# A change to a kernel

A Trainium2 kernel in raw Bass. Each change is traced through the code before it is run; then its result is given, and at the end why.

## The inputs

The reference program's inputs, by name, type and shape:

~~~text
x: float32 [8, 56, 128]
ctx_512: float32 [8, 1500, 64]
L0_attn_Wq: float32 [128, 128]
L0_attn_bq: float32 [128]
L0_attn_Wk: float32 [128, 128]
L0_attn_bk: float32 [128]
L0_attn_Wv: float32 [128, 128]
L0_attn_bv: float32 [128]
L0_attn_Wo: float32 [128, 128]
L0_attn_bo: float32 [128]
L0_xattn_ln1_g: float32 [128]
L0_xattn_ln1_b: float32 [128]
L0_xattn_ln2_g: float32 [128]
L0_xattn_ln2_b: float32 [128]
L0_xattn_a1_wq: float32 [16, 128, 32]
L0_xattn_a1_wk: float32 [16, 128, 32]
L0_xattn_a1_wv: float32 [16, 128, 32]
L0_xattn_a1_li1_w: float32 [512, 128]
L0_xattn_a1_li1_b: float32 [128]
L0_xattn_a1_lnx_g: float32 [128]
L0_xattn_a1_lnx_b: float32 [128]
L0_xattn_a1_lny_g: float32 [128]
L0_xattn_a1_lny_b: float32 [128]
L0_xattn_a1_ln3_g: float32 [128]
L0_xattn_a1_ln3_b: float32 [128]
L0_xattn_a1_li2_w: float32 [128, 512]
L0_xattn_a1_li2_b: float32 [512]
L0_xattn_a1_li3_w: float32 [512, 128]
L0_xattn_a1_li3_b: float32 [128]
L0_xattn_a2_wq: float32 [16, 128, 32]
L0_xattn_a2_wk: float32 [16, 64, 32]
L0_xattn_a2_wv: float32 [16, 64, 32]
L0_xattn_a2_li1_w: float32 [512, 128]
L0_xattn_a2_li1_b: float32 [128]
L0_xattn_a2_lnx_g: float32 [128]
L0_xattn_a2_lnx_b: float32 [128]
L0_xattn_a2_lny_g: float32 [64]
L0_xattn_a2_lny_b: float32 [64]
L0_xattn_a2_ln3_g: float32 [128]
L0_xattn_a2_ln3_b: float32 [128]
L0_xattn_a2_li2_w: float32 [128, 512]
L0_xattn_a2_li2_b: float32 [512]
L0_xattn_a2_li3_w: float32 [512, 128]
L0_xattn_a2_li3_b: float32 [128]
L0_ffn_weight: float32 [128, 128]
L0_ffn_bias: float32 [128]
L1_attn_conv_w: float32 [128, 4]
L1_attn_gate_w: float32 [128, 128]
L1_attn_gate_b: float32 [128]
L1_attn_mlp_up_w: float32 [512, 128]
L1_attn_mlp_up_b: float32 [512]
L1_attn_mlp_down_w: float32 [128, 512]
L1_attn_mlp_down_b: float32 [128]
L1_attn_state_in_w: float32 [512, 128]
L1_attn_state_out_w: float32 [128, 512]
L1_attn_state_decay_logit: float32 [4]
L1_attn_read_bits_w: float32 [18, 128]
L1_attn_write_bits_w: float32 [18, 128]
L1_attn_qkey_w: float32 [32, 128]
L1_attn_wkey_w: float32 [32, 128]
L1_attn_value_w: float32 [32, 128]
L1_attn_mem_out_w: float32 [128, 32]
L1_attn_write_gate_w: float32 [1, 128]
L1_attn_write_gate_b: float32 [1]
L1_attn_gate_long_w: float32 [1, 128]
L1_attn_gate_long_b: float32 [1]
L1_attn_gate_mem_w: float32 [1, 128]
L1_attn_gate_mem_b: float32 [1]
L1_xattn_Wq: float32 [128, 128]
L1_xattn_bq: float32 [128]
L1_xattn_Wk: float32 [64, 128]
L1_xattn_bk: float32 [128]
L1_xattn_Wv: float32 [64, 128]
L1_xattn_bv: float32 [128]
L1_xattn_Wo: float32 [128, 128]
L1_xattn_bo: float32 [128]
L1_ffn_gate_weight: float32 [8, 128]
L1_ffn_w_gate: float32 [8, 64, 128]
L1_ffn_w_up: float32 [8, 64, 128]
L1_ffn_w_down: float32 [8, 128, 64]
L1_ffn_ws_gate: float32 [128, 128]
L1_ffn_ws_up: float32 [128, 128]
L1_ffn_ws_down: float32 [128, 128]
~~~

## The kernel

This version passes the check below. Parts that the changes do not touch are left out, as marked.

~~~python
import itertools
from contextlib import ExitStack
import concourse.bass as bass
from concourse import mybir
F32 = mybir.dt.float32
BF16 = mybir.dt.bfloat16
I32 = mybir.dt.int32
ALU = mybir.AluOpType
ACT = mybir.ActivationFunctionType
X_AXIS = mybir.AxisListType.X
XY_AXES = mybir.AxisListType.XY
BATCH, SEQ, DM, CTX, CD = 8, 56, 128, 1500, 64
N = BATCH * SEQ
NP = N + 8
HEADS, TILES = 16, 4
PAIRS = BATCH // 2
CHUNKS, CP = 12, 125
ROWT = HEADS * SEQ // 128
TBLK, TB = 3, 500
HALF = N
FP6_MAX = 7.5
RING = 4
WARM, WARM2 = 6, 8
WARM_A, WARM_B, WARM_C, WARM_D, WARM_F, WARM_G, WARM_H = 8, 8, 6, 6, 70, 16, 10
MAGIC = 1.5 * 2.0 ** 23 / 8
class Signal:
    def __init__(self, sem, products):
        self.sem, self.products, self.made = sem, products, 0
    def done(self, product):
        assert self.products[self.made] == product, (product, self.products[self.made])
        self.made += 1
        return self.sem, 1
    def count(self, product):
        return self.products.index(product) + 1
def build(nc, packs, where, ctx512, out):
    with ExitStack() as ctx:
        def sb(name, shape, dt=F32):
            return ctx.enter_context(nc.sbuf_tensor(name, shape, dt))
        def sem(name):
            return ctx.enter_context(nc.semaphore(name))
        def sig(name, products):
            return Signal(sem(name), products)
        params = {p: sb("w_" + p, list(a.shape)) for p, a in packs.items() if p != "fifth"}
        params["fifth"] = params["third"][:, 0:packs["fifth"].shape[1]]
        def par(name, lo=0, hi=None, rows=128):
            p, at, n = where[name]
            return params[p][0:rows, at + lo:at + (n if hi is None else hi)]
        def col(name, j=0, rows=128):
            return par(name, j, j + 1, rows)
        psum = ctx.enter_context(nc.psum_tensor("psum", [128, 8, 512], F32))
        def bank(b, n=512, rows=128):
            return psum[0:rows, b, 0:n]
# ... lines 53 to 78 left out
        def spare(lo, shape, rows=128):
            n = shape[0] * (shape[1] if len(shape) > 1 else 1)
            v = qmem[0:rows, lo:lo + n]
            return v.rearrange("p (a b) -> p a b", b=shape[1]) if len(shape) > 1 else v
        SCRATCH = 12240
        scratch = sb("scratch", [128, SCRATCH])
        class Region:
            def __init__(self):
                self.at = 0
# ... lines 88 to 102 left out
        R = Region()
        vS = R.take([PAIRS, 1024])
        sc = R.take([2, HEADS * SEQ])
        ex = R.take([2, HEADS * SEQ])
# ... lines 107 to 111 left out
        R = Region()
        CR = {}
# ... lines 114 to 126 left out
        def p_high(slot):
            return CR["p"][0:CP, slot, :].bitcast(BF16).rearrange("p (n two) -> p n two", two=2)[:, :, 1]
        def yT_bank(b):
            return psum[:, b, 0:378].bitcast(BF16).rearrange("p (c t) -> p c t", t=126)
        loaded = {p: sem("loaded_" + p) for p in packs}
        raw_loaded = [sem(f"raw_loaded{g}") for g in range(PAIRS)]
        stored = sem("stored")
        ln_cen, ln_sq, ln_var, ln_log, ln_rstd = (sem("ln_" + n) for n in ("cen", "sq", "var", "log", "rstd"))
        tok_ones = sem("token_ones")
        tok_scaled = sem("token_scaled")
        y_ones = sem("y_ones")
        def y_ones_set(pool, done):
            for i in range(2):
                nc.gpsimd.memset(CR["yb", i][64:65, :], 1.0).then_inc(y_ones, 1)
                pool.wait_ge(y_ones, done + i + 1)
        pads_set = sem("pads_set")
        key_scaled = sem("key_weights_scaled")
        warm_set = sem("warm_set")
        cx_sum, cx_cen, cx_sq, cx_var, cx_log, cx_rstd = (
            sem("ctx_" + n) for n in ("sum", "cen", "sq", "var", "log", "rstd"))
        def keep_warm(n, b=2, constant=None):
            constant = par("mean").bitcast(BF16) if constant is None else constant
            for _ in range(n):
                nc.tensor.matmul(bank(b, 256), constant[:, 0:128], constant, start=True, stop=True)
        def ln_pe(pe, k, x, ready, value):
            pe.wait_ge(ready, value)
            if k == 0:
                pe.wait_ge(loaded["second"], 16)
            if x is not None:
                nc.tensor.matmul(bank(0, N), par("center"), x[:, 0:N], start=True, stop=True).then_inc(ln_cen, 1)
            if k:
                keep_warm(WARM)
            ln_mean(pe, k)
        def ln_mean(pe, k):
            pe.wait_ge(ln_sq, k + 1)
            nc.tensor.matmul(bank(1, N), par("mean"), sq[:, :], start=True, stop=True).then_inc(ln_var, 1)
            if k != 13:
                keep_warm(WARM2)
        centered = [0]
        def tables(name):
            nc.scalar.preload_act_table_set(name)
        LN_EXP = "natural_log_exp_and_others"
        def ln_act(act, k, x=None, ready=None, value=0):
            if x is None:
                centered[0] += 1
                act.wait_ge(ln_cen, centered[0])
            else:
                act.wait_ge(ready, value)
            nc.scalar.activation(sq[:, :], bank(0, N) if x is None else x, ACT.Square).then_inc(ln_sq, 1)
            act.wait_ge(ln_var, k + 1)
            nc.scalar.activation(lv[:, :], bank(1, N), ACT.Ln,
                                 bias=col("eps", 0 if x is None else 1)).then_inc(ln_log, 1)
            act.wait_ge(ln_log, k + 1)
            nc.scalar.activation(rstd[:, :], lv[:, :], ACT.Exp, scale=-0.5).then_inc(ln_rstd, 1)
        pairs = range(PAIRS)
        a0_pe = sig("attn0_pe", [f"q{j}" for j in range(4)] + [f"k{j}" for j in range(4)]
                    + [s for p in range(PAIRS + 1) for s in ([f"v{p}", f"s{p}"] if p < PAIRS else [])
                       + ([f"o{p-1}"] if p else [])] + ["out"])
        a0_act = sig("attn0_act", [f"q{j}" for j in range(4)] + [f"o{p}" for p in pairs])
        a0_dve = sig("attn0_dve", [f"k{j}" for j in range(4)] + [s for p in pairs for s in (f"v{p}", f"s{p}")] + ["sum"])
        ln_a = sig("norms_a_dve", ["x1", "xa", "xn_g", "xn", "yn_g", "yn"])
        a1_pe = sig("self_pe", [f"q{j}" for j in range(4)] + [f"k{j}" for j in range(4)] + [f"v{p}" for p in pairs]
                    + ["s0", "s1"] + [s for p in pairs for s in ([f"s{p+2}"] if p < PAIRS - 2 else [])
                                + ([f"o{p-1}"] if p else []) + [f"t{p}a", f"t{p}b"]] + [f"o{PAIRS-1}"])
        a1_act = sig("self_act", [f"q{j}" for j in range(4)] + [f"v{p}" for p in pairs]
                     + ["e0"] + [s for p in pairs for s in ([f"e{p+1}"] if p < PAIRS - 1 else [])
                                 + ([f"o{p-1}"] if p else []) + [f"t{p}"]]
                     + [f"o{PAIRS-1}"])
        a1_dve = sig("self_dve", [f"k{j}" for j in range(4)] + [f"v{p}" for p in pairs]
                     + ["max0", "sub0"] + [s for p in pairs for s in [f"sum{p}", f"rec{p}"]
                                           + ([f"max{p+1}", f"sub{p+1}"] if p < PAIRS - 1 else []) + [f"p{p}"]])
        a1_pool = sig("self_pool", [f"m{p}" for p in pairs])
        score_banks = psum[:, 2:6, 0:224].rearrange("p r (j t) -> p r j t", t=56)
        def attn0_pe(pe):
# ... lines 201 to 203 left out
            for name in "qk":
                if name == "q":
                    pe.wait_ge(loaded["first"], 16)
                for j in range(4):
                    b = (2, 3, 4, 5)[j] if name == "q" else (6, 7, 0, 1)[j]
                    nc.tensor.matmul(bank(b, N), par(f"w{name}0", 128 * j, 128 * j + 128), xT,
                                     start=True, stop=True).then_inc(*a0_pe.done(f"{name}{j}"))
            for p in range(PAIRS + 1):
                if p < PAIRS:
                    if p == 0:
                        pe.wait_ge(a0_dve.sem, a0_dve.count("k1"))
# ... lines 215 to 253 left out
            keep_warm(20, 7)
            pe.wait_ge(a0_act.sem, a0_act.count(f"o{PAIRS-1}"))
            pe.wait_ge(loaded["second"], 16)
            for j in range(4):
# ... lines 258 to 260 left out
        def attn0_act(act):
            for j in range(4):
                act.wait_ge(a0_pe.sem, a0_pe.count(f"q{j}"))
                nc.scalar.activation(qT[:, j, 0:N], bank(2 + j, N), ACT.Identity,
                                     bias=col("bq0", j)).then_inc(*a0_act.done(f"q{j}"))
            for p in pairs:
                act.wait_ge(a0_pe.sem, a0_pe.count(f"o{p}"))
                for i in range(2):
                    ins = nc.scalar.activation(
                        oT[:, :, 56 * (2 * p + i):56 * (2 * p + i) + 56],
                        bank(i, 224).rearrange("p (j t) -> p j t", t=56), ACT.Copy)
                ins.then_inc(*a0_act.done(f"o{p}"))
# ... lines 273 to 296 left out
        def crows(g):
            return slice(24 * g, 24 * g + 24)
        def bc(ap, n):
            return ap.unsqueeze(len(ap.shape)).to_broadcast(list(ap.shape) + [n])
        def context_sum(dve, g):
            dve.wait_ge(raw_loaded[g], 32)
            nc.vector.tensor_reduce(csum[:, crows(g)], raw[:, crows(g), :], X_AXIS, ALU.add).then_inc(cx_sum, 1)
        def context_center(pool, g):
            pool.wait_ge(cx_sum, g + 1)
            nc.gpsimd.tensor_scalar(csum[:, crows(g)], csum[:, crows(g)], 1.0 / CD, None,
                                    ALU.mult).then_inc(cx_cen, 1)
            pool.wait_ge(cx_cen, 2 * g + 1)
            nc.gpsimd.tensor_tensor(nrm[:, crows(g), :], raw[:, crows(g), :], bc(csum[:, crows(g)], CD),
                                    ALU.subtract).then_inc(cx_cen, 1)
            pool.wait_ge(cx_cen, 2 * g + 2)
        def context_square(act, g):
            act.wait_ge(cx_cen, 2 * g + 2)
            if g:
                act.wait_ge(cx_var, g)
            nc.scalar.activation(csq[:, :, :], nrm[:, crows(g), :], ACT.Square).then_inc(cx_sq, 1)
        def context_var(dve, g):
            dve.wait_ge(cx_sq, g + 1)
            nc.vector.tensor_reduce(cvar[:, crows(g)], csq[:, :, :], X_AXIS, ALU.add).then_inc(cx_var, 1)
        def context_rstd(act):
            act.wait_ge(cx_var, 4)
            nc.scalar.activation(cvar[:, :], cvar[:, :], ACT.Ln, scale=1.0 / CD,
                                 bias=col("eps", 0, CP)).then_inc(cx_log, 1)
            act.wait_ge(cx_log, 1)
            nc.scalar.activation(crstd[:, :], cvar[:, :], ACT.Exp, scale=-0.5).then_inc(cx_rstd, 1)
        def context_pool(pool):
            pool.wait_ge(a0_pe.sem, a0_pe.count(f"o{PAIRS-1}"))
            nc.gpsimd.memset(vS[:, :, :], 0.0).then_inc(pads_set, 1)
            for g in range(4):
                context_center(pool, g)
        def self_pe(pe):
# ... lines 332 to 340 left out
            for p in pairs:
                pe.wait_ge(a1_act.sem, a1_act.count(f"q{p}"))
                for i in range(2):
                    b = 2 * p + i
# ... lines 345 to 349 left out
            def scores(p):
                if p == 0:
                    pe.wait_ge(a1_act.sem, a1_act.count(f"v{PAIRS-1}"))
                    pe.wait_ge(a1_dve.sem, a1_dve.count(f"v{PAIRS-1}"))
                else:
                    keep_warm((0, 16, 24, 6)[p], 7)
# ... lines 356 to 365 left out
            def turned(p):
                keep_warm((6, 30)[p == 3], 7)
                pe.wait_ge(a1_dve.sem, a1_dve.count(f"p{p}"))
                if p:
                    pe.wait_ge(a1_act.sem, a1_act.count(f"t{p-1}"))
                for half in range(2):
                    for m in range(4 * half, 4 * half + 4):
                        mm = nc.tensor.transpose(psum[:, half, 128 * (m % 4):128 * (m % 4) + 128],
                                                 pr_[:, p % 2, 128 * m:128 * m + 128], par("ident"))
                    mm.then_inc(*a1_pe.done(f"t{p}{'ab'[half]}"))
            def outputs(p):
                keep_warm(WARM_D if p < PAIRS - 1 else 16, 7)
                pe.wait_ge(a1_act.sem, a1_act.count(f"t{p}"))
                if p:
                    pe.wait_ge(a1_act.sem, a1_act.count(f"o{p-1}"))
                for h in range(HEADS):
                    j, r = h // 4, h % 4
                    for i in range(2):
                        mm = nc.tensor.matmul(psum[32 * r:32 * r + 32, 6, 112 * j + 56 * i:112 * j + 56 * i + 56],
                                              vS[:, p, 512 * i + 32 * h:512 * i + 32 * h + 32],
                                              aT[:, h // 2, 64 * i:64 * i + 56], start=True, stop=True)
                mm.then_inc(*a1_pe.done(f"o{p}"))
            scores(0)
            scores(1)
            for p in pairs:
                if p < PAIRS - 2:
                    scores(p + 2)
                if p:
                    outputs(p - 1)
                turned(p)
            outputs(PAIRS - 1)
        def value_half(half, p):
            v = vS[64 * half:64 * half + 64, p, :].rearrange("p (x s c) -> p x s c", x=16, s=2)
            return v[:, :, half, :], psum[64 * half:64 * half + 64, 2 + p, :].rearrange("p (x c) -> p x c", x=16)
        def self_act(act):
            for j in range(4):
                act.wait_ge(a1_pe.sem, a1_pe.count(f"q{j}"))
                nc.scalar.activation(qT[:, j, 0:N], bank(2 + j, N), ACT.Copy,
                                     scale=32.0 ** -0.5).then_inc(*a1_act.done(f"q{j}"))
            act.wait_ge(pads_set, 3)
            for p in pairs:
                act.wait_ge(a1_pe.sem, a1_pe.count(f"v{p}"))
                dst, src = value_half(0, p)
                nc.scalar.activation(dst, src, ACT.Copy).then_inc(*a1_act.done(f"v{p}"))
            def exps(p):
                act.wait_ge(a1_dve.sem, a1_dve.count(f"sub{p}"))
                if p >= 2:
                    act.wait_ge(a1_dve.sem, a1_dve.count(f"p{p-2}"))
                nc.scalar.activation(ex[:, p % 2, :], sc[:, p % 2, :], ACT.Exp).then_inc(*a1_act.done(f"e{p}"))
            def output_copy(p):
                act.wait_ge(a1_pe.sem, a1_pe.count(f"o{p}"))
                nc.scalar.activation(oT[:, :, 112 * p:112 * p + 112],
                                     bank(6, 448).rearrange("p (j t) -> p j t", t=112),
                                     ACT.Copy).then_inc(*a1_act.done(f"o{p}"))
            exps(0)
            for p in pairs:
                if p < PAIRS - 1:
                    exps(p + 1)
                if p:
                    output_copy(p - 1)
                for half in range(2):
                    act.wait_ge(a1_pe.sem, a1_pe.count(f"t{p}{'ab'[half]}"))
                    ins = nc.scalar.activation(aT[:, 4 * half:4 * half + 4, :].rearrange("p a b -> p (a b)"),
                                               bank(half), ACT.Copy)
                ins.then_inc(*a1_act.done(f"t{p}"))
                if p == PAIRS - 2:
                    context_square(act, 2)
            output_copy(PAIRS - 1)
            context_square(act, 3)
        def self_pool(pool):
            pool.wait_ge(loaded["third"], 16)
            pool.wait_ge(loaded["second"], 16)
            for p in pairs:
                pool.wait_ge(a1_act.sem, a1_act.count(f"e{p}"))
                if p >= 2:
                    pool.wait_ge(a1_dve.sem, a1_dve.count(f"p{p-2}"))
                nc.gpsimd.tensor_tensor(
                    sc[:, p % 2, :].rearrange("p (x t) -> p x t", t=56),
                    ex[:, p % 2, :].rearrange("p (x t) -> p x t", t=56),
                    par("future").unsqueeze(1).to_broadcast([128, 16, 56]), ALU.mult).then_inc(*a1_pool.done(f"m{p}"))
            keys = par("a2_wk").rearrange("p (h d) -> p h d", d=65)[:, :, 0:64]
            nc.gpsimd.tensor_tensor(keys, keys, par("lnyg2").unsqueeze(1).to_broadcast([128, HEADS, CD]), ALU.mult
                                    ).then_inc(key_scaled, 1)
        def self_dve(dve):
            for j in range(4):
# ... lines 451 to 457 left out
            def scores_3d(p):
                return sc[:, p % 2, :].rearrange("p (r j t) -> p r j t", r=4, j=4)
            def subtract_max(p):
                dve.wait_ge(a1_pe.sem, a1_pe.count(f"s{p}"))
                nc.vector.tensor_reduce(mx16.rearrange("p (r j) -> p r j", r=4), score_banks, X_AXIS,
                                        ALU.max).then_inc(*a1_dve.done(f"max{p}"))
                dve.wait_ge(a1_dve.sem, a1_dve.count(f"max{p}"))
                nc.vector.tensor_tensor(scores_3d(p), score_banks, bc(mx16.rearrange("p (r j) -> p r j", r=4), 56),
                                        ALU.subtract).then_inc(*a1_dve.done(f"sub{p}"))
            subtract_max(0)
            for p in pairs:
                dve.wait_ge(a1_act.sem, a1_act.count(f"e{p}"))
                if p:
                    dve.wait_ge(a1_dve.sem, a1_dve.count(f"p{p-1}"))
# ... lines 472 to 475 left out
                dve.wait_ge(a1_dve.sem, a1_dve.count(f"rec{p}"))
                if p < PAIRS - 1:
                    subtract_max(p + 1)
                dve.wait_ge(a1_pool.sem, a1_pool.count(f"m{p}"))
# ... lines 480 to 484 left out
        class Mlp:
            def __init__(self, tag, k, proj=True):
                self.k = k
                self.pe = sig(tag + "_pe", ["proj"] * proj + [f"up{j}" for j in range(4)] + ["down"])
                self.act = sig(tag + "_act", [f"up{j}" for j in range(4)])
                self.dve = sig(tag + "_dve", ["xo", "hg", "h", "sum", "res"])
            def run_pe(self, pe, w, ready, value):
                pe.wait_ge(ready, value)
                for j in range(4):
                    mm = nc.tensor.matmul(bank(7, N), par(w + "_li1", 128 * j, 128 * j + 128), oT[:, j, :],
                                          start=(j == 0), stop=(j == 3))
                mm.then_inc(*self.pe.done("proj"))
                ln_pe(pe, self.k, xo, self.dve.sem, self.dve.count("xo"))
                pe.wait_ge(self.dve.sem, self.dve.count("h"))
                self.updown_pe(pe, w + "_li2", w + "_li3", xn)
            def updown_pe(self, pe, up, down, h):
                for j in range(4):
                    nc.tensor.matmul(bank(2 + j, N), par(up, 128 * j, 128 * j + 128), h[:, 0:N],
                                     start=True, stop=True).then_inc(*self.pe.done(f"up{j}"))
                for j in range(4):
                    pe.wait_ge(self.act.sem, self.act.count(f"up{j}"))
                    mm = nc.tensor.matmul(bank(6, N), par(down, 128 * j, 128 * j + 128), hm[:, j, :],
                                          start=(j == 0), stop=(j == 3))
                mm.then_inc(*self.pe.done("down"))
            def run_act(self, act, bias, f, table):
                tables(table)
                for j in range(4):
                    act.wait_ge(self.pe.sem, self.pe.count(f"up{j}"))
                    nc.scalar.activation(hm[:, j, :], bank(2 + j, N), f,
                                         bias=col(bias, j)).then_inc(*self.act.done(f"up{j}"))
                tables(LN_EXP)
            def run_dve(self, dve, w, x, beside):
                dve.wait_ge(self.pe.sem, self.pe.count("proj"))
                nc.vector.scalar_tensor_tensor(xo[:, 0:N], bank(7, N), col(w + "_li1_b"), x[:, 0:N], ALU.add,
                                               ALU.add).then_inc(*self.dve.done("xo"))
                if beside is not None:
                    beside()
                dve.wait_ge(ln_rstd, self.k + 1)
# ... lines 523 to 533 left out
        FRONT = [("T", 0), ("T", 1), ("Q", 0), ("Q", 1)] + [("M", u) for u in range(21)] + [("A", 0), ("A", 1)]
        LAG = 2
        M_LOTS = [(2, 2), (3, 2), (4, 2), (5, 2), (6, 2), (6, 2), (7, 2), (8, 2), (8, 2), (9, 2), (10, 1)]
        SIDE = (0, 1, 7)
        def low_on_pool(n):
            return n % 2 == 0 if n >= CHUNKS * (BATCH - 1) + 3 else n % CHUNKS not in (0, 1, 11)
# ... lines 540 to 553 left out
        def slot_of(h):
            return 8 * (h % 4 // 2) + 2 * (h // 4) + h % 2
        class Cross:
# ... lines 557 to 579 left out
            def freed(self, idx):
                return sum(u[0] not in "TN" for u, _ in self.order[:idx + 1])
            def wait_freed(self, eng, idx):
                u, b = self.order[idx]
                if u[0] == "T":
                    eng.wait_ge(self.y_set, 4 * b + 2 * u[1] + 2)
                elif u[0] == "N":
                    eng.wait_ge(self.mean_turned, 2 * b + u[1] + 1)
                else:
                    eng.wait_ge(self.aux_freed, self.freed(idx))
            def index(self, kind, k, b):
                return self.order.index(((kind, k), b))
            def pe_unit(self, pe, u, idx, b):
# ... lines 593 to 622 left out
                elif kind == "M":
                    if k == 0:
                        pe.wait_ge(self.y_set, 4 * (b + 1))
                        pe.wait_ge(self.q_high, 2 * (b + 1))
                        if b < 2:
                            pe.wait_ge(y_ones, 2 if self is cross1 else 4)
                    r, t = k // TBLK, k % TBLK
                    rows = slice(64 * (k % 2), 64 * (k % 2) + 64)
                    mm = nc.tensor.matmul(bank(B, TB), CR["qa", i][rows, 128 * r:128 * r + 128],
                                          CR[("yb", "ya")[k % 2], i][rows, TB * t:TB * t + TB], start=True, stop=True)
                elif kind == "A":
                    if k == 0:
                        pe.wait_ge(self.max_set, b + 1)
                    for r in range(4 * k, min(4 * k + 4, ROWT)):
                        mm = nc.tensor.matmul(psum[64:65, B, 128 * (r % 4):128 * (r % 4) + 128], nmx[:, r:r + 1],
                                              ident16[:, :], start=True, stop=True)
                elif kind == "N":
                    if k == 0:
                        pe.wait_ge(self.mean_set, b + 1)
                    for r in range(4 * k, min(4 * k + 4, ROWT)):
                        mm = nc.tensor.transpose(psum[0:64, B, 128 * (r % 4):128 * (r % 4) + 128], un[:, r, :],
                                                 par("ident"))
                else:
                    pe.wait_ge(self.mean_turned, 2 * b + 2)
                    for h in range(HEADS):
                        j, r = h // 4, h % 4
                        mm = nc.tensor.matmul(psum[32 * r:32 * r + 32, B, 56 * j:56 * j + 56],
                                              par(self.wv, 32 * h, 32 * h + 32, 64),
                                              usb[0:64, 56 * slot_of(h):56 * slot_of(h) + 56],
                                              start=True, stop=True)
                mm.then_inc(self.aux_ready, 1)
            def wait_low(self, pe, n):
                on_pool = low_on_pool(n)
                count = sum(low_on_pool(m) == on_pool for m in range(n + 1))
                pe.wait_ge(self.low_pool if on_pool else self.low_dve, count)
            def pv(self, pe, n, half):
                b, c = n // CHUNKS, n % CHUNKS
                t = tok[b % 3]
                sums = 6
                if half == 0:
                    pe.wait_ge(self.probs, n + 1)
                    if c == 0 and b:
                        pe.wait_ge(self.mean_set, b)
                    high = p_high(n % RING)
                    for r in range(ROWT):
                        rows = high[:, 128 * r:128 * r + 128]
                        nc.tensor.matmul(psum[:, sums, 65 * r:65 * r + 65], rows, t[:, c, 64:129],
                                         start=(c == 0 and r == 0), stop=False, skip_group_check=True)
                        nc.tensor.matmul(psum[:, sums, 65 * r:65 * r + 64], rows, t[:, c, 0:64],
                                         start=False, stop=False, skip_group_check=True)
                else:
                    self.wait_low(pe, n)
                    for r in range(ROWT):
                        mm = nc.tensor.matmul(psum[:, sums, 65 * r:65 * r + 65],
                                              CR["pl"][0:CP, n % RING, 128 * r:128 * r + 128], t[:, c, 64:129],
                                              start=False, stop=(c == CHUNKS - 1), skip_group_check=True)
                    mm.then_inc(self.pv_done, 1)
            def tokens_pe(self, pe, ready):
                pe.wait_ge(*ready)
                for k, u in enumerate(FRONT[0:2]):
                    self.pe_unit(pe, u, k, 0)
            def run_pe(self, pe, start):
                for k, u in enumerate(FRONT[2:]):
                    if u[0] == "Q":
                        pe.wait_ge(start.sem, start.count("q3"))
                    self.pe_unit(pe, u, k + 2, 0)
                for n in range(CHUNKS * BATCH):
                    b, c, i = n // CHUNKS, n % CHUNKS, n // CHUNKS % 2
                    lots = list(self.steps[b][c])
                    if n >= 2:
                        pe.wait_ge(self.probs, n - 1)
                    if n == 0:
                        keep_warm(14)
                    if c == 0:
                        self.wait_freed(pe, self.index("A", 1, b))
                        pe.wait_ge(self.y_set, 4 * (b + 1))
                    S = 2 + 2 * (n % 2)
                    for lhs, rhs, rows in ((CR["ya", i], CR["qa", i], 128), (CR["yb", i], CR["qb", i], 65)):
                        for f in range(2):
                            mm = nc.tensor.matmul(bank(S + f, HALF, CP), lhs[0:rows, CP * c:CP * c + CP],
                                                  rhs[0:rows, HALF * f:HALF * f + HALF],
                                                  start=(rows == 128), stop=(rows == 65), skip_group_check=True)
                    mm.then_inc(self.scores, 1)
                    for half in range(2):
                        if lots:
                            for unit in lots.pop(0):
                                self.pe_unit(pe, *unit)
                        if n >= LAG:
                            self.pv(pe, n - LAG, half)
                    for unit in itertools.chain(*lots):
                        self.pe_unit(pe, *unit)
                for n in range(CHUNKS * BATCH - LAG, CHUNKS * BATCH):
                    for half in range(2):
                        self.pv(pe, n, half)
                for unit in self.last:
                    keep_warm(4, 2)
                    self.pe_unit(pe, *unit)
                keep_warm(WARM_G, 2)
            def act_unit(self, act, u, idx, b):
                kind, k = u
                B, i = SIDE[idx % 3], b % 2
                if kind == "Q":
                    act.wait_ge(self.aux_ready, idx + 1)
                    if k == 0 and b >= 2:
                        act.wait_ge(self.aux_freed, self.freed(self.index("A", 1, b - 2)))
                    cols = slice(HALF * k, HALF * k + HALF)
                    nc.scalar.activation(CR["qa", i][0:64, cols], bank(B, HALF, 64), ACT.Copy)
                    ins = nc.scalar.activation(CR["qa", i][64:128, cols], bank(B, HALF, 64), ACT.Copy)
                    if self.biased:
                        ins = nc.scalar.activation(CR["qx", i][64:65, cols], psum[64:65, B, 0:HALF], ACT.Copy)
                    ins.then_inc(self.q_high, 1)
                elif kind == "T":
                    act.wait_ge(self.aux_ready, idx + 1)
                    cols = slice(6 * CP * k, 6 * CP * (k + 1))
                    for name, lo, hi in (("yb", 64, 128), ("ya", 0, 128)):
                        nc.scalar.activation(CR[name, i][0:hi - lo, cols].rearrange("p (c t) -> p c t", t=CP),
                                             yT_bank(B)[lo:hi, :, 0:CP], ACT.Copy).then_inc(self.y_set, 1)
                elif kind == "N":
                    act.wait_ge(self.aux_ready, idx + 1)
                    if k == 0 and b:
                        act.wait_ge(self.aux_ready, self.index("O", 0, b - 1) + 1)
                    lo, hi = (0, 512) if k == 0 else (512, 896)
                    if self is cross1:
                        ins = nc.scalar.activation(usb[0:64, lo:hi], bank(B, hi - lo, 64), ACT.Identity,
                                                   bias=col("lnyb", 0, 64), scale=col("lnyg", 0, 64))
                    else:
                        ins = nc.scalar.activation(usb[0:64, lo:hi], bank(B, hi - lo, 64), ACT.Copy)
                    ins.then_inc(self.mean_turned, 1)
            def tokens_act(self, act):
                for k, u in enumerate(FRONT[0:2]):
                    self.act_unit(act, u, k, 0)
            def run_act(self, act):
                for k, u in enumerate(FRONT[2:]):
                    self.act_unit(act, u, k + 2, 0)
                for n in range(CHUNKS * BATCH):
# ... lines 758 to 761 left out
                    S = 2 + 2 * (n % 2)
# ... lines 763 to 768 left out
            def low_part(self, eng, ops, n, done):
                eng.wait_ge(self.probs, n + 1)
                if n >= RING:
                    eng.wait_ge(self.pv_done, n - RING + 1)
                ops.tensor_tensor(CR["pl"][0:CP, n % RING, :], CR["p"][0:CP, n % RING, :], p_high(n % RING),
                                  ALU.subtract).then_inc(done, 1)
# ... lines 775 to 806 left out
            def mean(self, dve, b):
                sums = psum[:, 6, 0:65 * ROWT].rearrange("p (r d) -> p r d", d=65)
                dve.wait_ge(self.pv_done, CHUNKS * (b + 1))
                nc.vector.reciprocal(rec[:, 0:ROWT], sums[:, :, 64]).then_inc(self.rec_set, 1)
                dve.wait_ge(self.rec_set, b + 1)
                if b:
                    dve.wait_ge(self.aux_ready, self.index("N", 1, b - 1) + 1)
                nc.vector.tensor_tensor(un, sums[:, :, 0:64], bc(rec[:, 0:ROWT], 64), ALU.mult).then_inc(self.mean_set, 1)
# ... lines 815 to 831 left out
            def split_tokens(self, pool, b, k):
                i, lot = b % 3, slice(6 * k, 6 * k + 6)
                at = slice(CHUNKS * b + 6 * k, CHUNKS * b + 6 * k + 6)
                src = self.src[:, at, :]
                if self is cross1:
                    nc.gpsimd.tensor_tensor(src, src, bc(crstd[:, at], CD), ALU.mult).then_inc(tok_scaled, 1)
                    pool.wait_ge(tok_scaled, 2 * b + k + 1)
                nc.gpsimd.tensor_copy(tok[i][:, lot, 64:128], src).then_inc(self.tok_high, 1)
                pool.wait_ge(self.tok_high, 2 * b + k + 1)
                nc.gpsimd.tensor_tensor(tok[i][:, lot, 0:64], src, tok[i][:, lot, 64:128],
                                        ALU.subtract).then_inc(self.tok_set, 1)
            def run_pool(self, pool):
                for b in range(2):
                    for k in range(2):
                        self.split_tokens(pool, b, k)
                for n in range(CHUNKS * BATCH):
                    b, c = n // CHUNKS, n % CHUNKS
                    if low_on_pool(n):
                        self.low_part(pool, nc.gpsimd, n, self.low_pool)
                    if c in (1, 2) and b < BATCH - 2:
                        if b:
                            pool.wait_ge(self.pv_done, CHUNKS * b)
                        self.split_tokens(pool, b + 2, c - 1)
            def total_units(self):
                return self.freed(len(self.order) - 1)
        chain = sem("dve_chain")
        chained = [0]
        def link(dve, ins):
            chained[0] += 1
            ins.then_inc(chain, 1)
            dve.wait_ge(chain, chained[0])
# ... lines 863 to 868 left out
        mlp1, mlp2, mlp3 = Mlp("mlp1", 3), Mlp("mlp2", 6), Mlp("mlp3", 10, False)
        cross1 = Cross("cross1", nrm, "a2_wk", "a2_wv", False)
        cross2 = Cross("cross2", raw, "x_wk", "x_wv", True)
        def queries_pe(pe, w, x, ready, s):
            if w == "x_wq":
                pe.wait_ge(loaded["fifth"], 16)
            pe.wait_ge(*ready)
            for j in range(4):
                nc.tensor.matmul(bank(2 + j, N), par(w, 128 * j, 128 * j + 128), x[:, 0:N],
                                 start=True, stop=True).then_inc(*s.done(f"q{j}"))
        def queries_act(act, scale, s, done, bias=None):
            for j in range(4):
                act.wait_ge(s.sem, s.count(f"q{j}"))
                nc.scalar.activation(qT[:, j, 0:N], bank(2 + j, N), ACT.Identity,
                                     bias=bqs[:, j:j + 1] if bias else 0.0, scale=scale).then_inc(*done.done(f"q{j}"))
# ... lines 884 to 907 left out
        def fp6_weights_dve(dve):
            quantize(dve, par("ffn_w").rearrange("p (a b) -> p a b", b=32),
                     wq6[:, :].rearrange("p (a b) -> p a b", b=32), 128, 4).then_inc(*fp6_dve.done("w"))
        def fp6_weights_pe(pe):
            pe.wait_ge(fp6_dve.sem, fp6_dve.count("w"))
            nc.tensor.transpose(bank(7, 128), wq6[:, :], par("ident")).then_inc(*fp6_pe.done("wt"))
        def fp6_weights_act(act):
            act.wait_ge(fp6_pe.sem, fp6_pe.count("wt"))
            nc.scalar.activation(wT6[:, :], bank(7, 128), ACT.Copy).then_inc(*fp6_act.done("wt"))
# ... lines 917 to 930 left out
        def fp6_act_run(act):
            act.wait_ge(fp6_pe.sem, fp6_pe.count("xq"))
            nc.scalar.activation(t2[:, 0:N], bank(3, N), ACT.Copy).then_inc(*fp6_act.done("xq"))
        def fp6_dve_run(dve):
            dve.wait_ge(fp6_pe.sem, fp6_pe.count("xt"))
            y = f6[2].rearrange("p a b -> p (a b)")[0:112, :].rearrange("p (a b) -> p a b", b=32)
            quantize(dve, psum[0:112, 2, :].rearrange("p (a b) -> p a b", b=32), y, 112, 16
                     ).then_inc(*fp6_dve.done("x"))
            dve.wait_ge(fp6_pe.sem, fp6_pe.count("out"))
            nc.vector.scalar_tensor_tensor(t1[:, 0:N], bank(4, N), col("ffn_b"), x2[:, 0:N], ALU.add,
                                           ALU.add).then_inc(*fp6_dve.done("sum"))
# ... lines 942 to 948 left out
        R = Region()
# ... lines 950 to 976 left out
        R = Region()
        readT = xn
        def rows112(ap):
            return ap[0:112]
        def two_banks(b):
            return psum[0:112, b:b + 2, 0:448]
        def mem_pool_early(pool):
            pool.wait_ge(loaded["fifth"], 16)
            nc.gpsimd.tensor_scalar(bqs[:, :], par("x_bq"), 8.0 ** -0.5, None, ALU.mult).then_inc(bq_scaled, 1)
            pool.wait_ge(cross1.aux_freed, cross1.total_units())
            nc.gpsimd.memset(xp[:, :, 0:3], 0.0).then_inc(*m_pool.done("pads"))
        def mem_act_early(act):
            tables("sigmoid_and_others")
            act.wait_ge(loaded["fourth"], 16)
            nc.scalar.activation(dec[:, :], par("decay"), ACT.Sigmoid).then_inc(*m_act.done("decay"))
# ... lines 992 to 1039 left out
            pe.wait_ge(m_dve.sem, m_dve.count("same"))
# ... lines 1041 to 1111 left out
            pool.wait_ge(m_dve.sem, m_dve.count("count"))
# ... lines 1113 to 1162 left out
            dve.wait_ge(m_pe.sem, m_pe.count("same"))
            def wide(name):
                return par(name, rows=112).unsqueeze(1).to_broadcast([112, 2, 448])
            def flat(ap):
                return ap[0:112].rearrange("p (f a) b -> p f (a b)", f=2)
            nc.vector.scalar_tensor_tensor(flat(el), two_banks(3), 5.0, wide("later"), ALU.is_gt, ALU.mult
                                           ).then_inc(*m_dve.done("el"))
            nc.vector.scalar_tensor_tensor(flat(er), two_banks(5), 5.0, wide("earlier"), ALU.is_gt, ALU.mult
                                           ).then_inc(*m_dve.done("er"))
            dve.wait_ge(m_dve.sem, m_dve.count("el"))
            nc.vector.tensor_reduce(cnt[0:112], el[0:112], X_AXIS, ALU.add).then_inc(*m_dve.done("count"))
            dve.wait_ge(m_dve.sem, m_dve.count("count"))
# ... lines 1175 to 1179 left out
            def scan(k):
                if k == 0:
                    dve.wait_ge(m_pool.sem, m_pool.count("carry"))
                dve.wait_ge(m_pe.sem, m_pe.count(f"in{k}"))
                nc.vector.tensor_tensor_scan(state[:, k, :], carry[:, k, :], bank(k % 2, N), 0.0, ALU.mult, ALU.add
                                             ).then_inc(*m_dve.done(f"scan{k}"))
# ... lines 1186 to 1239 left out
        def s_same(h):
            return (h_ if h == 0 else hs)[0:112].rearrange("p (g t) -> p g t", g=4)
# ... lines 1242 to 1251 left out
        MOE_BANKS = [(4, 5, 1), (6, 0, 5), (2, 3, 0), (4, 7, 3)]
        def moe_gate_up(pe, j):
            nc.tensor.matmul(bank(MOE_BANKS[j][0], N), par("e_gate", 128 * j, 128 * j + 128), x2[:, 0:N],
                             start=True, stop=True).then_inc(*e_pe.done(f"g{j}"))
            nc.tensor.matmul(bank(MOE_BANKS[j][1], N), par("e_up", 128 * j, 128 * j + 128), x2[:, 0:N],
                             start=True, stop=True).then_inc(*e_pe.done(f"u{j}"))
        def moe_weight(pe, j):
            nc.tensor.matmul(bank(MOE_BANKS[j][2], N), par("expert_rows", 128 * j, 128 * j + 128, 8), combT,
                             start=True, stop=True).then_inc(*e_pe.done(f"c{j}"))
# ... lines 1261 to 1298 left out
                if j == 2:
                    act.wait_ge(e_pe.sem, e_pe.count("turn"))
                    nc.scalar.activation(combT, bank(1, N, 8), ACT.Copy).then_inc(*e_act.done("turn"))
                act.wait_ge(e_pe.sem, e_pe.count(f"g{j}"))
                nc.scalar.activation(hm[:, j, :], bank(MOE_BANKS[j][0], N), ACT.Silu).then_inc(*e_act.done(f"g{j}"))
            tables(LN_EXP)
        def moe_dve(dve):
            dve.wait_ge(e_act.sem, e_act.count("score"))
            other = rs[:, :, :].unsqueeze(2).to_broadcast([112, 4, 8, 8])
            own = bc(rs[:, :, :], 8)
            gt4, ge4 = (v[:, :, :].rearrange("p g (e f) -> p g e f", e=8) for v in (gt, ge))
            nc.vector.tensor_tensor(gt4, other, own, ALU.is_gt)
            link(dve, nc.vector.tensor_tensor(ge4, other, own, ALU.is_ge))
            link(dve, nc.vector.tensor_tensor(ge[:, :, :], ge[:, :, :],
                                              par("lower_index", rows=112).unsqueeze(1).to_broadcast([112, 4, 64]),
                                              ALU.mult))
            link(dve, nc.vector.tensor_tensor(gt[:, :, :], gt[:, :, :], ge[:, :, :], ALU.max))
            link(dve, nc.vector.tensor_reduce(rank[:, :, :], gt4, X_AXIS, ALU.add))
            link(dve, nc.vector.scalar_tensor_tensor(rsel[:, :, :], rank[:, :, :], 1.5, rs[:, :, :], ALU.is_lt, ALU.mult))
            link(dve, nc.vector.tensor_reduce(rtot[:, :], rsel[:, :, :], X_AXIS, ALU.add))
            link(dve, nc.vector.tensor_scalar(rtot[:, :], rtot[:, :], 1e-20, None, ALU.add))
            link(dve, nc.vector.reciprocal(rinv[:, :], rtot[:, :]))
            nc.vector.scalar_tensor_tensor(rsel[:, :, :], rsel[:, :, :], 2.5, bc(rinv[:, :], 8), ALU.mult,
                                           ALU.mult).then_inc(*e_dve.done("comb"))
            dve.wait_ge(e_pe.sem, e_pe.count("su"))
            dve.wait_ge(e_act.sem, e_act.count("sg"))
            nc.vector.tensor_tensor(shid, bank(3, N), shid, ALU.mult).then_inc(*e_dve.done("sh"))
            for step in ("u0", "u1", "c0", "u2", "c1", "u3", "c2", "c3"):
                j, b = int(step[1]), 1 if step[0] == "u" else 2
                dve.wait_ge(e_pe.sem, e_pe.count(step))
                if b == 1:
                    dve.wait_ge(e_act.sem, e_act.count(f"g{j}"))
                else:
                    dve.wait_ge(e_dve.sem, e_dve.count(f"u{j}"))
                nc.vector.tensor_tensor(hm[:, j, :], bank(MOE_BANKS[j][b], N), hm[:, j, :],
                                        ALU.mult).then_inc(*e_dve.done(step))
            dve.wait_ge(e_pe.sem, e_pe.count("out"))
            nc.vector.tensor_tensor(t1[:, 0:N], bank(6, N), x2[:, 0:N], ALU.add).then_inc(*e_dve.done("sum"))
        outer = sem("outer_sums")
        bq_scaled = sem("bq_scaled")
        x_pe = sig("x_out_pe", ["out"])
        x_dve = sig("x_out_dve", ["v2", "v3", "sum"])
        block = ctx.enter_context(nc.Block())
        @block.sync
        def _(sp):
            for p in ("first", "second", "third", "fourth"):
                sp.dma_start(params[p][:, :], packs[p]).then_inc(loaded[p], 16)
                if p == "second":
                    for b in range(BATCH):
                        sp.dma_start(raw[:, CHUNKS * b:CHUNKS * b + CHUNKS, :],
                                     ctx512[b].rearrange("(p c) d -> p c d", c=CHUNKS)).then_inc(raw_loaded[b // 2], 16)
            sp.wait_ge(mlp2.dve.sem, mlp2.dve.count("res"))
            sp.dma_start(params["fifth"], packs["fifth"]).then_inc(loaded["fifth"], 16)
            sp.wait_ge(ln_c.sem, ln_c.count("x6"))
            sp.dma_start(out, t2[:, 0:N]).then_inc(stored, 16)
            sp.wait_ge(stored, 16)
        @block.gpsimd
        def _(pool):
            for t in (qT, kT):
                nc.gpsimd.memset(t[:, :, N:NP], 0.0)
            nc.gpsimd.memset(yn[:, N:NP], 0.0).then_inc(pads_set, 1)
            nc.gpsimd.memset(pr_[:, :, :], 0.0).then_inc(pads_set, 1)
            context_pool(pool)
            self_pool(pool)
            nc.gpsimd.tensor_copy(ident16[:, :], par("ident")).then_inc(tok_ones, 1)
            pool.wait_ge(cx_var, 4)
            for i in range(3):
                pool.wait_ge(tok_ones, i + 1)
                nc.gpsimd.memset(tok[i][:, :, 128:129], 1.0).then_inc(tok_ones, 1)
            pool.wait_ge(tok_ones, 4)
            pool.wait_ge(a1_act.sem, a1_act.count(f"o{PAIRS-1}"))
            y_ones_set(pool, 0)
            pool.wait_ge(cx_rstd, 1)
            cross1.run_pool(pool)
            mem_pool_early(pool)
            mem_pool_run(pool)
            pool.wait_ge(m_dve.sem, m_dve.count("y"))
            y_ones_set(pool, 2)
            cross2.run_pool(pool)
        @block.scalar
        def _(act):
            tables(LN_EXP)
            attn0_act(act)
            ln_act(act, 0)
            ln_act(act, 1)
            context_square(act, 0)
            ln_act(act, 2)
            context_square(act, 1)
            self_act(act)
            ln_act(act, 3)
            context_rstd(act)
            act.wait_ge(loaded["third"], 16)
            mlp1.run_act(act, "a1_li2_b", ACT.Gelu, "gelu_and_others")
            ln_act(act, 4)
            ln_act(act, 5)
            cross1.tokens_act(act)
            queries_act(act, 32.0 ** -0.5, q2, q2_act)
            fp6_weights_act(act)
            cross1.run_act(act)
            ln_act(act, 6)
            mlp2.run_act(act, "a2_li2_b", ACT.Gelu, "gelu_and_others")
            ln_act(act, 7)
            fp6_act_run(act)
            ln_act(act, 8)
            ln_act(act, 9, x2[:, 0:N], ln_c.sem, ln_c.count("x3"))
            mem_act_early(act)
            mem_act_run(act)
            ln_act(act, 10, xo[:, 0:N], m_dve.sem, m_dve.count("y"))
            mlp3.run_act(act, "up_b", ACT.Silu, "silu_and_others")
            ln_act(act, 11)
            cross2.tokens_act(act)
            act.wait_ge(bq_scaled, 1)
            queries_act(act, 8.0 ** -0.5, q3, q3_act, bias=True)
            cross2.run_act(act)
            act.wait_ge(loaded["fifth"], 16)
            act.wait_ge(cross2.aux_freed, cross2.total_units())
            for j in range(2):
                nc.scalar.activation(oT[:, j, :], oT[:, j, :], ACT.Identity, bias=col("x_bv", j)
                                     ).then_inc(*q3_act.done(f"v{j}"))
            ln_act(act, 12)
            moe_act(act)
            ln_act(act, 13)
        def norm_dve(dve, k, out_, done, g=None, b=None):
            dve.wait_ge(ln_rstd, k + 1)
            if g is None:
                nc.vector.tensor_tensor(out_[:, 0:N], bank(0, N), rstd[:, :], ALU.mult).then_inc(*done)
                return
            link(dve, nc.vector.scalar_tensor_tensor(t2[:, 0:N], bank(0, N), col(g), rstd[:, :], ALU.mult, ALU.mult))
            nc.vector.tensor_scalar(out_[:, 0:N], t2[:, 0:N], col(b), None, ALU.add).then_inc(*done)
        @block.vector
        def _(dve):
            attn0_dve(dve)
            context_sum(dve, 0)
            context_sum(dve, 1)
            norm_dve(dve, 0, x1, ln_a.done("x1"))
            context_sum(dve, 2)
            context_sum(dve, 3)
# ... lines 1436 to 1457 left out
            nc.vector.tensor_scalar(xn[:, 0:N], t2[:, 0:N], col("a2_lnx_b"), None, ALU.add).then_inc(*ln_b.done("xn"))
            cross1.run_dve(dve)
            mlp2.run_dve(dve, "a2", xa, None)
            dve.wait_ge(mlp2.dve.sem, mlp2.dve.count("res"))
# ... lines 1462 to 1487 left out
        def _(pe):
# ... lines 1489 to 1492 left out
            self_pe(pe)
            mlp1.run_pe(pe, "a1", a1_act.sem, a1_act.count(f"o{PAIRS-1}"))
            ln_pe(pe, 4, t1, mlp1.dve.sem, mlp1.dve.count("res"))
            ln_pe(pe, 5, xa, ln_b.sem, ln_b.count("xb"))
            cross1.tokens_pe(pe, (ln_b.sem, ln_b.count("xn_g")))
            queries_pe(pe, "a2_wq", xn, (ln_b.sem, ln_b.count("xn")), q2)
            fp6_weights_pe(pe)
            pe.wait_ge(fp6_act.sem, fp6_act.count("wt"))
            cross1.run_pe(pe, q2_act)
            mlp2.run_pe(pe, "a2", cross1.aux_freed, cross1.total_units())
            ln_pe(pe, 7, t1, outer, 1)
            fp6_pe_run(pe)
# ... lines 1505 to 1523 left out
def _pad_heads(w):
    import numpy as np
    r = w.shape[0]
    out = np.zeros((r, 16, 32), w.dtype)
    out[:, :, :8] = w.reshape(r, 16, 8)
    return out.reshape(r, 512)
def _head_columns(v):
    return v.reshape(4, 128).T
def _row_tiles(w):
    n = w.shape[1]
    return w.reshape(4, 128, n).transpose(1, 0, 2).reshape(128, 4 * n)
def _key_weights(wk, bk):
    import numpy as np
    out = np.zeros((128, 16, 65), wk.dtype)
    for h in range(16):
        r = 32 * (h % 4)
        out[r:r + 32, h, :64] = wk[h].T
        out[r:r + 32, h, 64] = bk[h]
    return out.reshape(128, 16 * 65)
def _constants():
    import numpy as np
    f = np.float32
    P = np.arange(128)
# ... lines 1547 to 1554 left out
    same = (a // 56) == (b // 56)
    for name, m in (("later", same & (b < a)), ("earlier", same & (a < b))):
        c[name] = np.zeros((128, 448), f)
        c[name][:112] = np.tile(m.astype(f), (1, 4))
    c["ones"] = np.ones((128, 128), f)
    c["eps"] = np.tile(np.array([[1e-5, 1e-6, 1.0, 0.0]], f), (128, 1))
# ... lines 1561 to 1583 left out
    c["carry"] = np.tile((np.arange(448) % 56 != 0).astype(f), (128, 1))
# ... lines 1585 to 1590 left out
    c["lower_index"] = np.tile((e[None, :] < e[:, None]).astype(f).reshape(1, 64), (128, 1))
    return c
def _packs(i):
    import numpy as np
    f = np.float32
    def col(v):
        return np.asarray(v).reshape(-1, 1)
    def rows(v, n=128):
        return np.tile(np.asarray(v).reshape(1, -1), (n, 1))
    def fit(a):
        a = np.asarray(a)
        if a.shape[0] < 128:
            a = np.concatenate([a, np.zeros((128 - a.shape[0], a.shape[1]), a.dtype)])
        return a
# ... lines 1605 to 1621 left out
    X = "L0_xattn_"
# ... lines 1623 to 1642 left out
    A = "L1_attn_"
    fourth = {
# ... lines 1645 to 1652 left out
        "gate_long": np.tile(i[A + "gate_long_w"].T, (1, 128)), "gate_long_b": rows(i[A + "gate_long_b"]),
        "gate_mem": np.tile(i[A + "gate_mem_w"].T, (1, 128)), "gate_mem_b": rows(i[A + "gate_mem_b"]),
# ... lines 1655 to 1661 left out
    Y = "L1_xattn_"
# ... lines 1663 to 1672 left out
    E = "L1_ffn_"
# ... lines 1674 to 1681 left out
        at, cols = 0, []
# ... lines 1683 to 1689 left out
def kernel(**inputs):
# ... lines 1691 to 1698 left out
    for name, a in list(packed.items()) + [("ctx", _np.ascontiguousarray(inputs["ctx_512"]))]:
        arrays[name + "_dram"] = a
        aps[name] = nc.dram_tensor(name + "_dram", a.shape, _mybir.dt.from_np(a.dtype), kind="ExternalInput").ap()
    out = nc.dram_tensor("out_dram", (DM, N), F32, kind="ExternalOutput").ap()
# ... lines 1703 to 1708 left out
~~~

## The check

Each version is built for the chip and then run in the instruction-level simulator with its race detector on. The run must end, and the outputs must be finite and agree with the reference within bounds. A version can fail by a data race, a semaphore race, a deadlock, NaN or inf, wrong values, a read of memory that it has not written, or a refusal by the build. The simulator fills memory that was never written with NaN and refuses most reads of bytes that still belong to an earlier tile. The race detector takes semaphore waits and drains, with what follows from them, as order. Queue order serves between TensorE's matmuls and transposes, except in the row-tile case below; on another engine it does not order a compute instruction's write after an earlier compute instruction's read, whatever the distance. It also counts as data races, when nothing orders them, two engines on one PSUM bank and 32-partition quadrant, reads included; two matmuls from different row tiles of one tiling mode into one bank and quadrant; and two Pool instructions in which different Q7 cores both read or both write the same 16 partitions, the cores being counted from each operand's start partition. A wait on an engine's compute instruction covers its earlier compute instructions. Most reads of SBUF or PSUM bytes last written under another tensor's name are refused, padding included.

## Change 1, to the kernel above

~~~diff
--- before.py
+++ after.py
@@ -685,6 +685,8 @@
                 for k, u in enumerate(FRONT[2:]):
                     if u[0] == "Q":
                         pe.wait_ge(start.sem, start.count("q3"))
+                        if self is cross1:
+                            pe.wait_ge(key_scaled, 1)
                     self.pe_unit(pe, u, k + 2, 0)
                 for n in range(CHUNKS * BATCH):
                     b, c, i = n // CHUNKS, n % CHUNKS, n // CHUNKS % 2
@@ -1361,13 +1363,14 @@
             context_pool(pool)
             self_pool(pool)
             nc.gpsimd.tensor_copy(ident16[:, :], par("ident")).then_inc(tok_ones, 1)
+            pool.wait_ge(tok_ones, 1)
+            pool.wait_ge(a1_act.sem, a1_act.count(f"o{PAIRS-1}"))
+            y_ones_set(pool, 0)
             pool.wait_ge(cx_var, 4)
             for i in range(3):
                 pool.wait_ge(tok_ones, i + 1)
                 nc.gpsimd.memset(tok[i][:, :, 128:129], 1.0).then_inc(tok_ones, 1)
             pool.wait_ge(tok_ones, 4)
-            pool.wait_ge(a1_act.sem, a1_act.count(f"o{PAIRS-1}"))
-            y_ones_set(pool, 0)
             pool.wait_ge(cx_rstd, 1)
             cross1.run_pool(pool)
             mem_pool_early(pool)
~~~

### Trace

1. The diff has two hunks.
 - `Cross.run_pe`: in the front loop, before each Q unit, a `pe.wait_ge(key_scaled, 1)` is added for `cross1` only. It touches semaphore `key_scaled` and no memory.
 - Pool block: a `tok_ones >= 1` wait is added after the `ident16` copy. The `a1_act` "o3" wait and `y_ones_set(pool, 0)` move from after the three `tok` memsets to before `pool.wait_ge(cx_var, 4)`. This touches `CR["yb", 0]` and `CR["yb", 1]` row 64, `tok_ones`, `y_ones` and `cx_var`.

2. Can the new PE wait hang? The only printed increment is in `self_pool`: `nc.gpsimd.tensor_tensor(keys, keys, ...).then_inc(key_scaled, 1)`, once, so the value goes 0 to 1. FRONT[2:] has two Q entries, so the wait runs twice at the same threshold. The pool reaches that multiply after `m3`, which needs `e3` from ACT and `p1` from DVE. PE supplies the scores behind those in `self_pe`, which stands before `cross1.run_pe`. No cycle exists. `cross2` skips the wait.

3. Can the wait change sense for anyone? The semaphore is monotonic and no clear is printed. The added wait adds no increment, and the single increment of step 2 is all that can meet it, so no semaphore race comes from it. Whether the left-out part of `pe_unit` waits as well does not matter.

4. `tok_ones` values: the `ident16` copy gives 1. The new wait meets 1. The loop then waits 1, 2, 3 with increments to 2, 3, 4, and the closing wait is 4. The counts are unchanged and every increment has the same Pool source.

5. `y_ones` values: `y_ones_set(pool, 0)` gives 1 and 2, each followed by its own wait. The later call with `done=2` gives 3 and 4. The M unit waits 2 for `cross1` and 4 for `cross2`. The earlier call produces the same numbers. Each one-row memset starts at partition 64 and is waited for before the next Pool instruction, so no pair of Q7 cores overlaps unordered.

6. Does Pool now block something it used to feed? At the moved wait it needs `a1_act` "o3". ACT posts that in `output_copy(PAIRS - 1)`, after PE "o3", which needs `t3`, `p3` and `m3`. Pool has already issued `m3` in `self_pool`. Square 3 needs `cx_cen` 8, posted in `context_pool`, also earlier. `cx_var` then reaches 4 through ACT and DVE without Pool. This closes as free of deadlock.

7. What order did the memset lose? Formerly it followed `cx_var >= 4`. That value implies `cx_sq` 4, hence `context_square(act, 3)`, which ACT issues after `output_copy(3)`. So the old "o3" wait was already implied, and the moved memset loses exactly square 3 (writer of `csq`) and `context_var` 3 (reader of `csq`, writer of `cvar`), as well as any `context_var` not finished by then.

8. Do the `yb` bytes meet the old users of the scratch region? `vS`, `sc` and `ex` are taken from the first Region. The last reads are: `vS` by PE in `outputs(3)`; `sc` by DVE in `p3`; `ex` by Pool in `m3` and by DVE in `sum3`. PE "o3" follows `t3a`/`t3b`, which wait `p3`, and ACT "o3" waits PE "o3". The retained wait covers these three, and any `aT` or `pr_` placed there, since their last reads precede "o3" as well.

9. Do the `yb` bytes meet `csq` or `cvar`? The allocations of `csq`, `cvar`, `tok` and `yb` lie in left-out lines (53 to 78, 107 to 111, 114 to 126). If `csq` shared words with `yb` at partition 64, the Pool memset would race with ACT's square 3, since `csq` spans 125 partitions. The printed lines show the `cx_var` wait standing directly in front of the `tok` memsets and the "o3" wait directly in front of `y_ones_set`. Because "o3" was implied, its separate presence fits `yb` lying over attention buffers and `tok` over `csq`. That is an indication, not a proof.

10. Do the `tok` memsets keep their guard? `cx_var >= 4` still stands before them, and `cx_rstd` still stands before `run_pool`. Row 64 of `yb` is not written by the T copies: `("yb", 64, 128)` fills rows 0 to 63, so the ones survive until the scores read 65 rows.

11. Weighing: waits, counts and liveness hold. The riskiest access is the earlier memset of `CR["yb", i][64:65, :]`, ordered by `pool.wait_ge(a1_act.sem, a1_act.count(f"o{PAIRS-1}"))` against the attention buffers. A data race with `csq` remains possible through unseen placement, but nothing printed shows it. The forecast is a pass, with a data race as the runner-up.

Verdict before the run: it passes the check (chance of passing: 63 in 100).

### Result

The version passed the check.

## Why change 1 passed

A near version failed with a data race:

~~~text
RaceCondition: Serialization hazard (Pool instruction with Q7 core 4 writing SBUF partitions 64-79 then Pool instruction with Q7 core 0 writing SBUF partitions 64-79): the earlier instruction is Pool instruction #24 and engine Pool is only synchronized with Pool instructions through #22 when the current instruction issues; two Q7 cores both reading, or both writing, the same 16 SBUF partitions at the same time can corrupt data and hang the Pool engine (seen on trn2 hardware). Make the Pool engine wait for the earlier instruction's completion before it issues the current one.
Earlier instruction:
[cut]
~~~

From that version to this one:

~~~diff
--- before.py
+++ after.py
@@ -1364,4 +1364,5 @@
             self_pool(pool)
             nc.gpsimd.tensor_copy(ident16[:, :], par("ident")).then_inc(tok_ones, 1)
+            pool.wait_ge(tok_ones, 1)
             pool.wait_ge(a1_act.sem, a1_act.count(f"o{PAIRS-1}"))
             y_ones_set(pool, 0)
~~~

The easiest place to break is the hand-over from `nc.gpsimd.tensor_copy(ident16[:, :], par("ident"))` to the first memset of `CR["yb", i][64:65, :]`. The rule is in the check and the message: Q7 cores are counted from each operand's start partition, and two cores writing the same 16 partitions need a completion wait. The GPSIMD page likewise says that consecutive Pool instructions are no barrier between cores.

The copy starts at partition 0, so its core 4 writes 64-79. The memset starts at 64, so its core 0 writes there. The near version, without `pool.wait_ge(tok_ones, 1)`, failed with exactly that core pair. The message cuts the instructions' text, so the copy is only likely to be #24. Its remaining wait, on `a1_act.count(f"o{PAIRS-1}")`, reaches Pool only through `m3`, which comes before the key multiply and the copy. That fits "only synchronized with Pool instructions through #22".

The added wait meets the copy's own increment and covers earlier Pool work too. Inside `y_ones_set`, `pool.wait_ge(y_ones, done + i + 1)` finishes each memset before the next Pool instruction. Before the change, the loop's first `pool.wait_ge(tok_ones, i + 1)` and `pool.wait_ge(tok_ones, 4)` stood between copy and memset.

On a chip. No chip run of this version is shown, and a pass in the simulator leaves that open.

The trace in hindsight. The forecast was right, but the deciding line got only a count. Step 4 notes "The new wait meets 1" without asking what it orders. Step 5 looks from each memset forward to "the next Pool instruction", and never back to the `ident16` copy, whose core 4 shares 64-79 with the memset's core 0. Its conclusion on Q7 cores holds because of the step 4 wait, which it does not name. One word goes too far: step 7's "exactly". The memset also left its place behind the three `tok` memsets, and some of the DVE work ahead of `context_var` 3 is in left-out lines. The recounts stand: `tok_ones` reaches 4, `y_ones` 2 and then 4, `cx_cen` 8.

Step 9 rested on left-out allocations and on a guess from where the old waits stood. The pass settles its doubt about `csq` and `yb` for the checker; the addresses themselves remain unprinted. Step 11 names the attention buffers and `csq` as the closing concerns, not the Pool pair.

To carry over. When a Pool instruction whose operand starts at a nonzero partition is moved, check the Pool instructions now before and after it, counting Q7 cores from each operand's start, and find the completion wait or explicit drain between every pair in which different cores both read or both write the same 16 partitions.
